# A change to a kernel

A Trainium2 kernel in Tile for eight cores. Each change is traced through the code before it is run; then its result is given, and at the end why.

## The inputs

From the reference program:

~~~python
kernel_name = 'mk_audio_tower_d1_tok_aud1d768_r4_af593a'
~~~

The reference program's inputs, by name, type and shape, before any split over the cores:

~~~text
x: bfloat16 [4, 120000]
L0_tok_cw0: bfloat16 [128, 1, 10]
L0_tok_cb0: bfloat16 [128]
L0_tok_gw0: bfloat16 [128]
L0_tok_gb0: bfloat16 [128]
L0_tok_cw1: bfloat16 [128, 128, 3]
L0_tok_cb1: bfloat16 [128]
L0_tok_gw1: bfloat16 [128]
L0_tok_gb1: bfloat16 [128]
L0_tok_cw2: bfloat16 [128, 128, 3]
L0_tok_cb2: bfloat16 [128]
L0_tok_gw2: bfloat16 [128]
L0_tok_gb2: bfloat16 [128]
L0_tok_cw3: bfloat16 [128, 128, 3]
L0_tok_cb3: bfloat16 [128]
L0_tok_gw3: bfloat16 [128]
L0_tok_gb3: bfloat16 [128]
L0_tok_cw4: bfloat16 [128, 128, 3]
L0_tok_cb4: bfloat16 [128]
L0_tok_gw4: bfloat16 [128]
L0_tok_gb4: bfloat16 [128]
L0_tok_cw5: bfloat16 [128, 128, 2]
L0_tok_cb5: bfloat16 [128]
L0_tok_gw5: bfloat16 [128]
L0_tok_gb5: bfloat16 [128]
L0_tok_pw: bfloat16 [192, 128]
L0_tok_pb: bfloat16 [192]
L0_attn_W_Q: bfloat16 [12, 192, 64]
L0_attn_b_Q: bfloat16 [12, 64]
L0_attn_W_K: bfloat16 [12, 192, 64]
L0_attn_b_K: bfloat16 [12, 64]
L0_attn_W_V: bfloat16 [12, 192, 64]
L0_attn_b_V: bfloat16 [12, 64]
L0_attn_W_O: bfloat16 [12, 64, 192]
L0_attn_b_O: bfloat16 [192]
L0_ffn_gate_w: bfloat16 [192, 8]
L0_ffn_gate_b: bfloat16 [8]
L0_ffn_w1: bfloat16 [8, 192, 768]
L0_ffn_b1: bfloat16 [8, 768]
L0_ffn_w2: bfloat16 [8, 768, 192]
L0_ffn_b2: bfloat16 [8, 192]
~~~

## The kernel

This version passes the check below. Parts that the changes do not touch are left out, as marked.

~~~python
import numpy as np
from concourse import mybir, bass
from concourse.libnrt import PhysicalAddress, get_dma_mask_from_physical
from concourse.replica_groups import logical_to_physical_core_id
F32 = mybir.dt.float32
BF = mybir.dt.bfloat16
F16 = mybir.dt.float16
I32 = mybir.dt.int32
ACT = mybir.ActivationFunctionType
ALU = mybir.AluOpType
AX = mybir.AxisListType.X
G8 = [list(range(8))]
# ... lines 13 to 35 left out
class Pack:
    def __init__(self):
        self.parts, self.at, self.w = [], {}, 0
    def add(self, name, a):
        b = np.zeros((128, a.shape[1]))
        b[: a.shape[0]] = a
        self.at[name] = (self.w, a.shape[0], a.shape[1])
        self.parts.append(b)
        self.w += a.shape[1]
# ... lines 45 to 49 left out
def arms(tc, nc, send):
    for arm in tc.SwitchCoreId([mybir.EngineType.Pool]):
# ... lines 52 to 61 left out
def push(cc, sem, dst, src, route, t, engines=None):
    pa, eng = route(t)
    if engines is not None:
        eng = [e for e in eng if e in engines] if not isinstance(engines, int) else eng[:engines]
    cc.remote_dma(dst, src, remote_sem=sem, pid=pa.pnc, routing_id=pa.rid,
                  dma_engine_mask=sum(1 << e for e in eng))
def kernel(tc, ins, outs):
# ... lines 69 to 71 left out
    V, S, T, Q = nc.vector, nc.scalar, nc.tensor, nc.gpsimd
# ... lines 73 to 128 left out
    import contextlib
    es = contextlib.ExitStack()
    with es:
        sb = es.enter_context(tc.sbuf_pool(name="sb", bufs=1))
        wk = es.enter_context(tc.sbuf_pool(name="wk", bufs=2))
        pm = es.enter_context(tc.psum_pool(name="pm", bufs=1))
# ... lines 135 to 139 left out
        for k, n in enumerate(("cb", "gw", "gb")):
# ... lines 141 to 147 left out
        ones16 = sb.tile([128, 128], BF, name="ones16")
# ... lines 149 to 151 left out
        V.memset(ones16[:], 1.0)
# ... lines 153 to 158 left out
        cc = es.enter_context(tc.collective(
            replica_groups=G8, sems=6,
            shared_outs=[st_r[1][:], st_r[2][:], st_r[3][:], st_r[4][:], Y4[:], prt_r[:], fin[:]]))
        cvs = es.enter_context(contextlib.ExitStack())
        cv = cvs.enter_context(tc.sbuf_pool(name="cv", bufs=1))
# ... lines 164 to 182 left out
        S.activation(wrm[:, 1:2], wrm[:, 0:1], ACT.Gelu_apprx_tanh)
        prm = cv.tile([24, 128], BF, name="prm")
        Q.memset(prm[:], 0.0)
        for L in range(1, 6):
            for k, n in enumerate(("cb", "gw", "gb")):
# ... lines 188 to 203 left out
        rows = sb.tile([1, 384], BF, name="rows")
        nc.sync.dma_start(out=rows[:, 0:192], in_=ins["L0_tok_pb"][None, :])
        nc.sync.dma_start(out=rows[:, 192:384], in_=ins["L0_attn_b_O"][None, :])
# ... lines 207 to 214 left out
        wq = {}
        for n in "QKV":
# ... lines 217 to 223 left out
            wq[n] = (a, b)
# ... lines 225 to 234 left out
        ppre = es.enter_context(contextlib.ExitStack())
        pp = ppre.enter_context(tc.psum_pool(name="pp", bufs=2))
        pd = ppre.enter_context(tc.psum_pool(name="pd", bufs=1))
# ... lines 238 to 245 left out
        pg = pm.tile([120, 126], F32, name="m")
        def mm(o, l, r, st, sp=False):
            T.matmul(o, l, r, start=st, stop=sp, skip_group_check=True)
        def warm(o, n, w=512):
            for _ in range(n):
                mm(o[:, 0:w], ones16[:], wz[:, 0:w], True, True)
        sched = es.enter_context(contextlib.ExitStack())
        sched.enter_context(tc.manual_schedule(engines={mybir.EngineType.PE}))
        pdw = pd.tile([128, 512], F32, name="pdw")
        warm(pdw, 5)
        def gram(k):
            X_ = (XA, XB)[k]
            for i in range(4):
                mm(pg[:, 0:125], X_[0:125, 120 * i:120 * i + 120], X_[0:125, 120 * i:120 * i + 125], k == 0 and i == 0)
                mm(pg[:, 125:126], X_[0:125, 120 * i:120 * i + 120], ones16[0:125, 0:1], False, k == 1 and i == 3)
        XE = [cv.tile([125, 24, 32], BF, name=f"XE{k}") for k in range(2)]
        XT = cv.tile([128, 6, P], BF, name="XT")
        def expand(k, eng):
            a = (XA, XB)[k][0:125, 0:32]
            eng(out=XE[k][:], in_=bass.AP(a.tensor, a.offset, [a.ap[0], [20, 24], [1, 32]]))
# ... lines 266 to 272 left out
        for j in range(4):
            o = cwp[:, j, 5 * j:5 * j + 10]
            Q.tensor_copy(out=bass.AP(o.tensor, o.offset, [o.ap[0], [32, 4], [1, 10]]), in_=cwx[:, 0:10].unsqueeze(1).to_broadcast([128, 4, 10]))
        expand(1, S.copy)
        V.tensor_tensor(out=zz[:], in0=pg[:, 0:125].unsqueeze(1).to_broadcast([120, 2, 125]), in1=Mdo, op=ALU.mult)
        V.tensor_copy(out=R[:, 10:11], in_=pg[:, 125:126])
        V.tensor_reduce(out=R[:, 0:10].rearrange("p (a b) -> p a b", a=2), in_=zz[:].rearrange("p a (j b) -> p a b j", b=5), axis=AX, op=ALU.add)
        V.tensor_copy(out=ucf[:], in_=K32("msk"))
        V.tensor_tensor(out=ucf[:, 0:10], in0=uc[:], in1=K32("msk")[:, 0:10], op=ALU.mult)
        V.tensor_scalar_mul(out=ucn[:], in0=ucf[:, 0:10], scalar1=-1.0)
        V.tensor_copy(out=cwf[:], in_=cwx[:])
# ... lines 284 to 286 left out
        S.copy(out=wta[:], in_=t1[:])
# ... lines 288 to 291 left out
        S.copy(out=wc0[:], in_=t2[:])
# ... lines 293 to 301 left out
        pt1 = pm.tile([11, 11], F32, name="m")
# ... lines 303 to 308 left out
        V.tensor_tensor(out=sg[:, 0:11], in0=pt1[:], in1=K32("csm"), op=ALU.mult)
        V.tensor_scalar_mul(out=sg[:, 11:12], in0=pt1[:, 10:11], scalar1=1.0 / T_L[0])
        px1 = windows(0)
        pv = pm.tile([128, 12], F32, name="m")
# ... lines 313 to 315 left out
        V.tensor_copy(out=ms0[:, 0:1], in_=pv[:, 11:12])
        V.tensor_tensor_reduce(out=jk[:], in0=pv[:, 0:11], in1=cwf[:, 0:11], scale=1.0, scalar=EPS, op0=ALU.mult, op1=ALU.add, accum_out=ms0[:, 1:2])
        S.copy(out=XT[:, 3:6, :], in_=px0[:])
# ... lines 319 to 329 left out
        V.tensor_scalar_mul(out=ngw[:, 0:1], in0=cwf[:, 11:12], scalar1=-1.0)
        V.tensor_tensor(out=cbg[:, 0:1], in0=cwf[:, 10:11], in1=cwf[:, 11:12], op=ALU.mult)
        pst = pm.tile([128, 2], F32, name="m")
        mm(pst[:], K32("G"), ms0[:], True, True)
        def coef(L, pst):
# ... lines 335 to 340 left out
            S.activation(msq[:], pst[:, 0:1], ACT.Square, scale=F_L[L])
# ... lines 342 to 350 left out
        Q.tensor_copy(out=W[0:1, 0, 0:1], in_=A0[0:1, :])
        Q.tensor_copy(out=w1b[0:1, 0, 0:1], in_=A0[0:1, :])
# ... lines 353 to 355 left out
        V.tensor_copy(out=XT[:, 0:3, :], in_=px1[:])
        pwT = sb.tile([128, 192], BF, name="pwT")
        def params():
            t0 = pm.tile([128, 24], BF, name="m")
# ... lines 360 to 369 left out
        one32 = sb.tile([1, 1], F32, name="one32")
        Q.memset(one32[:], 1.0)
        def proj_weights():
            t4 = pm.tile([128, 192], BF, name="m")
            for a in range(2):
                T.transpose(t4[:, 96 * a:96 * a + 96], pw[:, a, :], ident[0:96, 0:96])
            V.tensor_copy(out=pwT[:], in_=t4[:])
            pmn = cv.tile([128, 1], F32, name="pmn")
            V.tensor_reduce(out=pmn[:], in_=pwT[:], axis=AX, op=ALU.add)
            V.tensor_scalar_mul(out=pmn[:], in0=pmn[:], scalar1=1.0 / 192)
            Q.tensor_scalar(out=pwc[:], in0=pwT[:], scalar1=pmn[:], scalar2=None, op0=ALU.subtract)
        def proj_bias():
            bmn = cv.tile([1, 1], F32, name="bmn")
            pbc = cv.tile([1, 192], F32, name="pbc")
            V.tensor_reduce(out=bmn[:], in_=rows[:, 0:192], axis=AX, op=ALU.add)
            V.tensor_scalar_mul(out=bmn[:], in0=bmn[:], scalar1=1.0 / 192)
            Q.tensor_scalar(out=pbc[:], in0=rows[:, 0:192], scalar1=bmn[:], scalar2=None, op0=ALU.subtract)
            t5 = pm.tile([128, 2], F32, name="m")
            mm(t5[:, 0:1], pbc[:, 0:128], one32[:], True)
            mm(t5[0:64, 1:2], pbc[:, 128:192], one32[:], False, True)
# ... lines 390 to 392 left out
        def gate_weights():
            g0 = pm.tile([128, 8], F32, name="m")
            mm(g0[:], ones16[:], gwr[:, 0, :], True)
            mm(g0[:], ones16[0:64, :], gwr[0:64, 1, :], False, True)
# ... lines 397 to 405 left out
        for L in range(2, 6):
            side[3 + L] = lambda L=L: conv_weights(L, lambda: pm.tile([128, 3, 128], BF, name="m"))
        ppre.close()
# ... lines 409 to 420 left out
        def conv_bank(L, py, i0, n):
            src = hs[L - 1]
            if i0 == 0:
                for k, (r, s) in enumerate(taps(L, 0)):
# ... lines 425 to 458 left out
        def pair_stats(L, nslot, wt):
# ... lines 460 to 467 left out
            pst = pm.tile([128, 2], F32, name="m")
# ... lines 469 to 471 left out
        pA = es.enter_context(contextlib.ExitStack())
        pc0 = pA.enter_context(tc.psum_pool(name="pc0", bufs=2))
        py1 = pA.enter_context(tc.psum_pool(name="py1", bufs=3))
        groups = [[23]] + [[2 * k, 2 * k + 1] for k in range(11)] + [[22]]
        pys = {}
        def gelu(out, in_, A, B):
            S.activation(out, in_, ACT.Gelu_apprx_tanh, bias=B[:], scale=A[:])
# ... lines 479 to 485 left out
            pys[m] = py = py1.tile([128, 512], F32, name="py")
# ... lines 487 to 492 left out
        for gi, grp in enumerate(groups):
            pc_ = pc0.tile([128, 2, 512], F32, name="pc")
            for j in range(4):
                for k, b in enumerate(grp):
                    q, g = b // 4, b % 4
                    mm(pc_[:, k, j * P:(j + 1) * P], wc0[32 * g:32 * g + 32, j, :], XT[32 * g:32 * g + 32, q, :], j == 0, j == 3)
            n = len(grp)
            if n == 2:
                gelu_rows(h0, 4 * grp[0], 8, pc_, A0, B0)
            else:
                gelu_rows(h0, 4 * grp[0], 4, pc_[:, 0, :], A0, B0)
            if gi in side:
                side[gi]()
            if gi >= 2:
                l1_bank(gi - 2)
            elif gi == 1:
                warm(py1.tile([128, 512], F32, name="py"), 6)
        l1_bank(11)
        A1, B1 = pair_stats(1, 12, (pc_[:, 0, :], 6))
        Q.tensor_copy(out=W[0:1, 0, 768:769], in_=A1[0:1, :])
        nc.gpsimd.dma_start(out=W[:, :, 768:1920], in_=ins["L0_ffn_w2"].rearrange("e (p a) d -> p e (a d)", a=6))
        for m in (11, 10, 9):
            gelu_rows(hs[1], 4 * m, 4, pys[m], A1, B1)
        for a, n in ((24, 12), (12, 12), (4, 8), (0, 4)):
            gelu(hs[1][:, a:a + n, 0:P], y1[:, a:a + n, :], A1, B1)
        pA.close()
        pB = es.enter_context(contextlib.ExitStack())
        p2 = pB.enter_context(tc.psum_pool(name="p2", bufs=2))
        p1 = pB.enter_context(tc.psum_pool(name="p1", bufs=3))
        def two():
            return p2.tile([128, 2, 512], F32, name="two")
        def one():
            return p1.tile([128, 512], F32, name="one")
        def bank(L, b, py, n=4):
            conv_bank(L, py, n * b, n)
            bank_stats(L, py, n * b, n, b)
            if b == 0:
                kprep(L)
        def pair(L, b, t):
            conv_bank(L, t[:, 1, :], 4 * b + 4, 4)
            conv_bank(L, t[:, 0, :], 4 * b, 4)
            bank_stats(L, t[:, 1, :], 4 * b + 4, 4, b + 1)
            bank_stats(L, t[:, 0, :], 4 * b, 4, b)
        t45, t23, t1, t0 = two(), two(), one(), one()
        pair(2, 4, t45)
        pair(2, 2, t23)
        bank(2, 1, t1)
        bank(2, 0, t0)
        u2 = one()
        A, B = pair_stats(2, 6, (u2, 5))
        gelu_rows(hs[2], 16, 8, t45, A, B)
        gelu_rows(hs[2], 8, 8, t23, A, B)
        gelu_rows(hs[2], 4, 4, t1, A, B)
        gelu_rows(hs[2], 0, 4, t0, A, B)
        bank(3, 2, u2)
        u1, u0 = two(), two()
        bank(3, 1, u1[:, 0, :])
        bank(3, 0, u0[:, 0, :])
        v1, v0 = one(), one()
        A, B = pair_stats(3, 3, (v1, 5))
        gelu_rows(hs[3], 8, 4, u2, A, B)
        gelu_rows(hs[3], 4, 4, u1[:, 0, :], A, B)
        gelu_rows(hs[3], 0, 4, u0[:, 0, :], A, B)
        bank(4, 1, v1, 3)
        bank(4, 0, v0, 3)
        Y4f = Y4[:].rearrange("c s n -> c (s n)")
        for b, v_ in ((1, v1), (0, v0)):
            S.copy(out=Y4f[:, bass.ds(s_act * 756 + 378 * b, 378)], in_=v_[:, 0:378])
        arms(tc, nc, lambda r, route: push(cc, cc.sems[3], Y4[:, r & 1, :], Y4[:, r & 1, :], route, r ^ 1))
        p5 = two()
        A, B = pair_stats(4, 2, (p5[:, 0, :], 5))
        h4 = cv.tile([128, 2, 6 * P], BF, name="h4")
        h4r = h4[:].rearrange("c s (r p) -> c s r p", p=P)
        for s in range(2):
            gelu(h4[:, s, :], Y4[:, s, :], A, B)
            for k in range(2):
                mm(p5[:, s, 0:P], wc[5][:, k, :], h4r[:, s, (5, 0)[k], :], k == 0, k == 1)
            for k in range(2):
                mm(p5[:, s, P:3 * P], wc[5][:, k, :], h4r[:, s, 1 + k:4 + k:2, :], k == 0, k == 1)
        p5r = p5[:, :, 0:3 * P].rearrange("c s (r p) -> c s r p", p=P)
        V.bn_stats(out=bst[5][:, 0, :], in_=p5r[:, 0, :, 0:125])
        V.bn_stats(out=bst[5][:, 1, :], in_=p5r[:, 1, 1:3, 0:125])
        V.bn_stats(out=bst[5][:, 2, :], in_=p5r[:, 1, 0, 0:124])
        so = moments(5, 3, par(5, 0), K1c[:, 5:6])
        pst = pm.tile([128, 2], F32, name="m")
        mm(pst[:], K32("G"), so[:], True, True)
# ... lines 579 to 584 stand in the diff
        cvs.close()
        at = es.enter_context(tc.sbuf_pool(name="at", bufs=1, reuse_waits="tile"))
        pC = es.enter_context(contextlib.ExitStack())
        phc = pC.enter_context(tc.psum_pool(name="phc", bufs=2))
        xTa = at.tile([128, 768], BF, name="xTa")
        xTb = at.tile([65, 768], BF, name="xTb")
        Q.memset(xTa[:, 750:768], 0.0)
        Q.memset(xTb[:], 1.0)
        Q.memset(xTb[:, 750:768], 0.0)
        qT = at.tile([128, 3, 768], BF, name="qT")
        kT = at.tile([128, 3, 768], BF, name="kT")
        va = at.tile([128, 6, 6, 65], BF, name="va")
# ... lines 597 to 603 stand in the diff
        hc = {}
        for s in range(2):
            c = c5[:, 375 * s:375 * s + 375]
            for a, n in ((0, 128), (1, 64)):
                hc[s, a] = h = phc.tile([128, 512], F32, name=f"hc{a}")
                mm(h[0:n, 0:375], pwc[:, 128 * a:128 * a + n], c, True, True)
                if s == 0:
                    V.tensor_scalar(out=xh[0:n, a, :], in0=h[0:n, 0:375], scalar1=pbT[0:n, a:a + 1], scalar2=None, op0=ALU.add)
                    V.tensor_tensor(out=sq[0:n, s, a, :], in0=xh[0:n, a, :], in1=xh[0:n, a, :], op=ALU.mult)
                else:
                    S.activation(sq[0:n, s, a, :], h[0:n, 0:375], ACT.Square, bias=pbT[0:n, a:a + 1])
        for s in range(2):
            ss = phc.tile([128, 512], F32, name="ss")
            mm(ss[:, 0:375], ones16[:], sq[:, s, 0, :], True)
            mm(ss[:, 0:375], ones16[0:64, :], sq[0:64, s, 1, :], False, True)
            S.activation(lnv[:, s, :], ss[:, 0:375], ACT.Ln, bias=epst[:], scale=1.0 / 192)
            S.activation(lnv[:, s, :], lnv[:, s, :], ACT.Exp, scale=-0.5)
# ... lines 621 to 652 stand in the diff
        col = {}
        for pi, pc_ in enumerate(pieces):
            for i, c in pc_:
# ... lines 656 to 683 stand in the diff
                    mm(zp[:, qt, :], pts[:, c:c + 128], va[:, i, h, :], i == 0, i == qt)
            V.reciprocal(out=rca[:, h, :], in_=zp[:, :, 64])
# ... lines 686 to 724 stand in the diff
        bad = at.tile([1, 1], I32, name="bad")
        rcf = rca[:].rearrange("p h q -> p (h q)")
        V.tensor_scalar(out=okf[:], in0=rcf, scalar1=1e-30, scalar2=None, op0=ALU.is_ge)
        V.scalar_tensor_tensor(out=okf[:], in0=rcf, scalar=1e24, in1=okf[:], op0=ALU.is_le, op1=ALU.mult)
        V.tensor_reduce(out=oks[:], in_=okf[:], axis=AX, op=ALU.min)
# ... lines 730 to 741 stand in the diff
                for r in range(3):
                    mm(o(s, r), hlf[:], rows[:, 192:384], r != 1)
            for a in range(3):
                if a == 2 and first:
                    flip(2)
                for s in range(2):
                    for r in range(3):
                        mm(o(s, r), zT[:, a, 375 * s + r:375 * s + r + 373:3], wo[:, a, :], False, a == 2)
            for s in range(2):
# ... lines 751 to 760 stand in the diff
            pb16 = at.tile([128, 768], BF, name="pb16")
            pTt = at.tile([128, 768], BF, name="pTt")
            trm = at.tile([128, 768], F32, name="trm")
            msk = at.tile([128, 1408], BF, name="msk")
            sm = at.tile([128, 4], F32, name="sm")
            nc.sync.dma_start(out=msk[:], in_=caut[:, :])
            zf = z[:].rearrange("p q h m -> p (q h m)")
            vf = va[:].rearrange("p k h m -> p (k h m)")
            qc = at.tile([64, 2, 768], BF, name="qc")
            kc = at.tile([64, 2, 768], BF, name="kc")
            with tc.For_i(0, 3, 1) as t:
                for hh in range(2):
                    for dst, src in ((qc, qT), (kc, kT)):
                        V.tensor_copy(out=dst[:, hh, :], in_=src[64 * hh:64 * hh + 64].rearrange("c t n -> c (t n)")[:, bass.ds(t * 768, 768)])
                with tc.For_i(0, 6, 1) as qt:
# ... lines 776 to 782 stand in the diff
                        V.scalar_tensor_tensor(out=sc[:], in0=trm[:], scalar=1e5, in1=sc[:], op0=ALU.mult, op1=ALU.add)
                        V.tensor_scalar_add(out=sc[:], in0=sc[:], scalar1=-1e5)
                        V.tensor_reduce(out=sm[:, 0:1], in_=sc[:], axis=AX, op=ALU.max)
# ... lines 786 to 792 stand in the diff
                        zp = pm.tile([128, 65], F32, name="m")
                        for i in range(6):
                            mm(zp[:], pTt[:, 128 * i:128 * i + 128], vf[:, bass.ds(t * 130 + (i * 390 + hh * 65), 65)], i == 0, i == 5)
                        V.reciprocal(out=sm[:, 2:3], in_=zp[:, 64:65])
                        V.tensor_scalar(out=zf[:, bass.ds(t * 128 + qt * 384 + o, 64)], in0=zp[:, 0:64], scalar1=sm[:, 2:3], scalar2=None, op0=ALU.mult)
            with tc.For_i(0, 3, 1) as t:
                pt = pm.tile([128, 768], BF, name="m")
                for qt in range(6):
                    T.transpose(pt[:, 128 * qt:128 * qt + 128], zf[:, bass.ds(t * 128 + qt * 384, 128)], ident)
                V.tensor_copy(out=zT[:].rearrange("c t n -> c (t n)")[:, bass.ds(t * 768, 768)], in_=pt[:])
            w_out(False)
        arms(tc, nc, lambda r, route: push(cc, cc.sems[4], prt_r[:], part[:, 1 - (r & 1), :, :], route, r ^ 1))
        x2 = at.tile([125, 3, 192], F32, name="x2")
        x2h = at.tile([125, 3, 192], BF, name="x2h")
        pre = at.tile([125, 3, 192], F32, name="pre")
        V.tensor_tensor(out=pre[:].rearrange("p a d -> p (a d)"), in0=hres[:].rearrange("p a d -> p (a d)"),
                        in1=part[:].rearrange("p s a d -> p (s a d)")[:, bass.ds(s_dve * 576, 576)], op=ALU.add)
        cc.wait_inc(cc.sems[4], 16, acquire=[prt_r[:]])
        pE.close()
        pF = es.enter_context(contextlib.ExitStack())
        pr = pF.enter_context(tc.psum_pool(name="pr", bufs=1))
        b6 = at.tile([125, 3, 6], F32, name="ln2b")
        mv = at.tile([125, 3, 2], F32, name="ln2mv")
        ve = at.tile([125, 3], F32, name="ln2ve")
        rs = at.tile([125, 3], F32, name="ln2rs")
        nm = at.tile([125, 3], F32, name="ln2nm")
        pta = pr.tile([128, 3, 128], BF, name="pta2")
        ptb = pr.tile([64, 3, 128], BF, name="ptb2")
        for r in range(3):
            V.tensor_tensor(out=x2[:, r, :], in0=pre[:, r, :], in1=prt_r[:, r, :], op=ALU.add)
            S.copy(out=x2h[:, r, :], in_=x2[:, r, :])
            V.bn_stats(out=b6[:, r, :], in_=x2[:, r, :])
            T.transpose(pta[:, r, 0:125], x2h[:, r, 0:128], ident[0:125, 0:125])
            T.transpose(ptb[:, r, 0:125], x2h[:, r, 128:192], ident[0:125, 0:125])
        for r in range(3):
            V.bn_aggr(out=mv[:, r, :], in_=b6[:, r, :])
        V.tensor_scalar(out=ve[:], in0=mv[:, :, 1], scalar1=EPS, scalar2=None, op0=ALU.add)
        Q.tensor_tensor(out=rs[:], in0=ve[:], in1=K32("nh")[0:125, 0:3], op=ALU.pow)
        xga = at.tile([128, 3, 125], BF, name="xga")
        xgb = at.tile([64, 3, 125], BF, name="xgb")
        S.copy(out=xga[:], in_=pta[:, :, 0:125])
        V.tensor_copy(out=xgb[:], in_=ptb[:, :, 0:125])
        pl = pr.tile([125, 3, 8], F32, name="pl")
        for r in range(3):
            for k in range(2):
                mm(pl[:, r, :], xga[:, r, :], gwc[:, k, 0, :], k == 0)
                mm(pl[:, r, :], xgb[:, r, :], gwc[0:64, k, 1, :], False, k == 1)
        lg = at.tile([125, 3, 8], F32, name="lg")
        for r in range(3):
            V.scalar_tensor_tensor(out=lg[:, r, :], in0=pl[:, r, :], scalar=rs[:, r:r + 1], in1=gbt[:], op0=ALU.mult, op1=ALU.add)
        mx = at.tile([125, 3], F32, name="mx")
        oh = at.tile([125, 3, 8], F32, name="oh")
        V.tensor_reduce(out=mx[:], in_=lg[:], axis=AX, op=ALU.max)
        V.tensor_tensor(out=oh[:], in0=lg[:], in1=mx[:].unsqueeze(2).to_broadcast([125, 3, 8]), op=ALU.is_equal)
        e8 = K32("e8")[0:125, :].unsqueeze(1).to_broadcast([125, 3, 8])
        V.tensor_tensor(out=oh[:], in0=oh[:], in1=e8, op=ALU.mult)
        V.tensor_reduce(out=mx[:], in_=oh[:], axis=AX, op=ALU.max)
        oh16 = at.tile([125, 3, 8], BF, name="oh16")
        V.tensor_tensor(out=oh16[:], in0=mx[:].unsqueeze(2).to_broadcast([125, 3, 8]), in1=e8, op=ALU.is_equal)
        xm = at.tile([125, 3, 193], BF, name="xm")
        Q.memset(xm[:, :, 192:193], 1.0)
        Q.tensor_tensor(out=nm[:], in0=mv[:, :, 0], in1=rs[:], op=ALU.mult)
        Q.tensor_scalar_mul(out=nm[:], in0=nm[:], scalar1=-1.0)
        for r in range(3):
            S.activation(xm[:, r, 0:192], x2[:, r, :], ACT.Identity, bias=nm[:, r:r + 1], scale=rs[:, r:r + 1])
        prk = pr.tile([128, 4, 8], F32, name="prk")
        for r in range(3):
            mm(prk[:, 3, :], ones16[0:125, :], oh16[:, r, :], r == 0)
        for r in range(3):
            for r2 in range(r):
                mm(prk[0:125, r, :], ones16[0:125, 0:125], oh16[:, r2, :], False)
            mm(prk[0:125, r, :], K16("stri")[0:125, 0:125], oh16[:, r, :], False, True)
        z24 = at.tile([128, 8, 3], F32, name="z24")
        V.tensor_tensor(out=z24[:], in0=prk[:, 3, :].unsqueeze(2).to_broadcast([128, 8, 3]), in1=K32("k128").rearrange("p (e k) -> p e k", k=3), op=ALU.is_gt)
        m24_ = at.tile([128, 8, 24], F32, name="m24_")
        V.tensor_tensor(out=m24_[:], in0=z24[:].rearrange("p e k -> p (e k)").unsqueeze(1).to_broadcast([128, 8, 24]), in1=K32("m24").rearrange("p (e k) -> p e k", k=24), op=ALU.mult)
        off = at.tile([128, 8], F32, name="off")
        V.tensor_reduce(out=off[:], in_=m24_[:], axis=AX, op=ALU.add)
        sl3 = at.tile([125, 3, 8], F32, name="sl3")
        V.tensor_tensor(out=sl3[:], in0=prk[0:125, 0:3, :], in1=off[0:125, :].unsqueeze(1).to_broadcast([125, 3, 8]), op=ALU.add)
        V.tensor_tensor(out=sl3[:], in0=sl3[:], in1=oh16[:], op=ALU.mult)
        slot = at.tile([125, 3], F32, name="slot")
        V.tensor_reduce(out=slot[:], in_=sl3[:], axis=AX, op=ALU.add)
        ebf = at.tile([1, NB, 7], F32, name="ebf")
        V.tensor_tensor(out=ebf[:], in0=off[0:1, 1:8].unsqueeze(1).to_broadcast([1, NB, 7]), in1=K32("b7")[0:1, :].rearrange("p (b k) -> p b k", k=7), op=ALU.is_le)
        eb = at.tile([1, NB], F32, name="eb")
        V.tensor_reduce(out=eb[:], in_=ebf[:], axis=AX, op=ALU.add)
        ebi = at.tile([1, NB], I32, name="ebi")
        V.tensor_copy(out=ebi[:], in_=eb[:])
        nbf = at.tile([1, 1], F32, name="nbf")
        nbi = at.tile([1, 1], I32, name="nbi")
        V.tensor_reduce(out=nbf[:], in_=z24[0:1].rearrange("p e k -> p (e k)"), axis=AX, op=ALU.add)
        V.tensor_copy(out=nbi[:], in_=nbf[:])
        Pm = at.tile([125, 3, NB * 128], BF, name="Pm")
        dg = at.tile([125, 3, 125], F16, name="dg")
        sbc = at.tile([128, 375], F16, name="sbc")
        for r in range(3):
            V.tensor_scalar(out=Pm[:, r, 0:NF * 128], in0=iot[:, 0:NF * 128], scalar1=slot[:, r:r + 1], scalar2=None, op0=ALU.is_equal)
        for r in range(3):
            V.tensor_scalar(out=dg[:, r, :], in0=ident[0:125, 0:125], scalar1=slot[:, r:r + 1], scalar2=None, op0=ALU.mult)
        poh = pr.tile([8, 3, 128], BF, name="poh")
        for r in range(3):
            T.transpose(poh[:, r, 0:125], oh16[:, r, :], ident[0:125, 0:125])
        ohT = at.tile([8, 3, 125], BF, name="ohT")
        S.copy(out=ohT[:], in_=poh[:, :, 0:125])
        pF.close()
        pG = es.enter_context(contextlib.ExitStack())
        phT = pG.enter_context(tc.psum_pool(name="phT", bufs=4))
        pyo = pG.enter_context(tc.psum_pool(name="pyo", bufs=1))
        pfo = pG.enter_context(tc.psum_pool(name="pfo", bufs=1))
        wbp = pG.enter_context(tc.sbuf_pool(name="wbp", bufs=3))
# ... lines 904 to 908 left out
        sG = pG.enter_context(tc.manual_schedule(engines={mybir.EngineType.PE}))
        def out_of(r):
            return pf[:, r // 2, 192 * (r % 2):192 * (r % 2) + 192]
        def gather(b0, n):
            c = slice(128 * b0, 128 * (b0 + n))
            for dst, f0, f1, eng in ((xsa, 0, 128, V.tensor_copy), (xsb, 128, 193, S.copy)):
# ... lines 915 to 918 left out
                eng(out=dst[:, c], in_=px[0:f1 - f0, 0:128 * n])
        hT = {}
        S.activation(wk.tile([1, 2], F32, name="wg")[:], part[0:1, 0, 0, 0:2], ACT.Gelu)
        def up(b):
            ev = nc.vector.value_load(ebi[0:1, b:b + 1], min_val=0, max_val=7)
            wb = wbp.tile([128, 1920], BF, name="wb")
            wbb = wbp.tile([65, 768], BF, name="wbb")
            V.tensor_copy(out=wb[:], in_=W[:].rearrange("p e f -> p (e f)")[:, bass.ds(ev * 1920, 1920)])
            V.tensor_copy(out=wbb[:], in_=w1b[:].rearrange("p e f -> p (e f)")[:, bass.ds(ev * 768, 768)])
            c = slice(128 * b, 128 * b + 128)
            h = wbp.tile([128, 6, 128], BF, name="hT")
            for u in range(2):
                ph = phT.tile([128, 512], F32, name="phT")
                for k in range(3):
                    f = 3 * u + k
                    o = ph[:, 128 * k:128 * k + 128]
                    mm(o, wb[:, f:768:6], xsa[:, c], k == 0)
                    mm(o, wbb[:, f:768:6], xsb[:, c], False, True)
                S.activation(h[:, 3 * u:3 * u + 3, :].rearrange("p a b -> p (a b)"), ph[:, 0:384], ACT.Gelu)
            hT[b] = h, wb
        def down(b):
            h, wb = hT[b]
            py = pyo.tile([128, 192], F32, name="pyo")
            for f in range(6):
                mm(py[:], h[:, f, :], wb[:, 768 + 192 * f:960 + 192 * f], f == 0, f == 5)
            S.copy(out=ys[:, b, :], in_=py[:])
# ... lines 945 to 947 left out
        def token_rows(b0, b1):
            pbc = phT.tile([128, 512], F32, name="phT")
            mm(pbc[:, 0:375], onesh[:], dg[:].rearrange("p a b -> p (a b)"), True, True)
            S.copy(out=sbc[:], in_=pbc[:, 0:375])
# ... lines 952 to 980 left out
        pG.close()
# ... lines 982 to 986 left out
        for r in range(8):
            b, s = r // 2, r % 2
            n = 125 - s
            eng = nc.sync if r % 2 == 0 else nc.scalar
            eng.dma_start(out=out[b, 375 * s:375 * s + 3 * n, :].rearrange("(p t) d -> p (t d)", t=3), in_=fin[0:n, r, :])
        for b in range(4):
            nc.sync.dma_start(out=out[b, 747:749, :].rearrange("t d -> (t d)").unsqueeze(0), in_=fin[124:125, 2 * b + 1, 0:384])
~~~

## The check

Each version is built for the chip and then run in the instruction-level simulator with its race detector on. The run must end, and the outputs must be finite and agree with the reference within bounds. A version can fail by a data race, a semaphore race, a deadlock, NaN or inf, wrong values, a read of memory that it has not written, or a refusal by the build. The simulator fills memory that was never written with NaN and refuses most reads of bytes that still belong to an earlier tile. Tile gives a tile its slot at its first write; tiles of one tag take their slots in the order in which the code first writes them, while other ready work may be reordered; a deadlock over slots is found when the kernel is built.

## Change 1, to the kernel above

~~~diff
--- before.py
+++ after.py
@@ -579,6 +579,8 @@
         A5, B5 = coef(5, pst)
         c5 = sb.tile([128, 750], BF, name="c5")
         c5r = c5[:].rearrange("c (s p r) -> c s r p", s=2, r=3)
+        sact = es.enter_context(contextlib.ExitStack())
+        sact.enter_context(tc.manual_schedule(engines={mybir.EngineType.Activation}))
         gelu(c5r[:, :, 0:2, :], p5r[:, :, 1:3, 0:125], A5, B5)
         gelu(c5r[:, :, 2, :], p5r[:, :, 0, 0:125], A5, B5)
         pB.close()
@@ -597,7 +599,7 @@
         Q.memset(qT[:, :, 750:768], 0.0)
         Q.memset(kT[:, :, 750:768], 0.0)
         Q.memset(va[:, :, :, 64:65], 1.0)
-        S.activation(wk.tile([1, 2], F32, name="wl")[:], one32[:].to_broadcast([1, 2]), ACT.Ln)
+        S.preload_act_table_set("natural_log_exp_and_others")
         sq = at.tile([128, 2, 2, 375], BF, name="sq")
         lnv = at.tile([128, 2, 375], F32, name="lnv")
         xh = at.tile([128, 2, 375], F32, name="xh")
@@ -621,32 +623,30 @@
             for a, n, x_ in ((0, 128, xTa), (1, 64, xTb)):
                 V.scalar_tensor_tensor(out=x_[0:n, 375 * s:375 * s + 375], in0=hc[s, a][0:n, 0:375], scalar=pbT[0:n, a:a + 1], in1=lnv[0:n, s, :], op0=ALU.add, op1=ALU.mult)
         pC.close()
+        pz = es.enter_context(tc.psum_pool(name="pz", bufs=1))
         pD = es.enter_context(contextlib.ExitStack())
         pqk = pD.enter_context(tc.psum_pool(name="pqk", bufs=3))
-        pz = pD.enter_context(tc.psum_pool(name="pz", bufs=1))
+        turn = [0]
+        def bank1(shape, dt=F32):
+            turn[0] ^= 1
+            return pz.tile(shape, dt, name="z") if turn[0] else pm.tile(shape, dt, name="m")
         c5o = at.tile([128, 375], BF, name="c5o")
         hres = at.tile([125, 3, 192], F32, name="hres")
-        def qk(t):
-            for n, dst in (("Q", qT), ("K", kT)):
-                ps = pqk.tile([128, 2, 512], F32, name="ps")
-                wa, wb = wq[n]
-                for s in range(2):
-                    c = slice(375 * s, 375 * s + 375)
-                    mm(ps[:, s, 0:375], wa[:, 2 * t:2 * t + 2, :].rearrange("d h m -> d (h m)"), xTa[:, c], True)
-                    mm(ps[:, s, 0:375], wb[:, 2 * t:2 * t + 2, :].rearrange("d h m -> d (h m)"), xTb[:, c], False, True)
-                o = dst[:, t, 0:750].rearrange("c (s n) -> c s n", s=2)
-                if n == "Q" and t == 0:
-                    S.copy(out=o, in_=ps[:, :, 0:375])
-                else:
-                    V.tensor_copy(out=o, in_=ps[:, :, 0:375])
+        def proj(n, t, s, eng=None):
+            dst = qT if n == "Q" else kT
+            ps = bank1([128, 512])
+            wa, wb = wq[n]
+            c = slice(375 * s, 375 * s + 375)
+            mm(ps[:, 0:375], wa[:, 2 * t:2 * t + 2, :].rearrange("d h m -> d (h m)"), xTa[:, c], True)
+            mm(ps[:, 0:375], wb[:, 2 * t:2 * t + 2, :].rearrange("d h m -> d (h m)"), xTb[:, c], False, True)
+            (eng or V.tensor_copy)(out=dst[:, t, c], in_=ps[:, 0:375])
         def val(t):
-            ps = pqk.tile([128, 2, 512], F32, name="ps")
-            for k in range(2):
-                a, b = wq["V"]
-                c = slice(128 * (t + k), 128 * (t + k) + 128)
-                mm(ps[:, k, 0:384], xTa[:, c], a[:].rearrange("d h m -> d (h m)"), True)
-                mm(ps[:, k, 0:384], xTb[:, c], b[:].rearrange("d h m -> d (h m)"), False, True)
-            V.tensor_copy(out=va[:, t:t + 2, :, 0:64], in_=ps[:, :, 0:384].rearrange("p k (h m) -> p k h m", m=64))
+            ps = bank1([128, 512])
+            a, b = wq["V"]
+            c = slice(128 * t, 128 * t + 128)
+            mm(ps[:, 0:384], xTa[:, c], a[:].rearrange("d h m -> d (h m)"), True)
+            mm(ps[:, 0:384], xTb[:, c], b[:].rearrange("d h m -> d (h m)"), False, True)
+            V.tensor_copy(out=va[:, t, :, 0:64], in_=ps[:, 0:384].rearrange("p (h m) -> p h m", m=64))
         pieces = [[(0, 0), (4, 768)], [(1, 0), (3, 640)], [(2, 0), (5, 512)]]
         base = [0, 1024, 2048]
         widths = [1024, 1024, 640]
@@ -656,28 +656,32 @@
                 col[i] = base[pi] + c
         z = at.tile([128, 6, 6, 64], BF, name="z")
         rca = at.tile([128, 6, 6], F32, name="rca")
-        ptp = pD.enter_context(tc.sbuf_pool(name="ptp", bufs=3))
+        ptp = pD.enter_context(tc.sbuf_pool(name="ptp", bufs=4))
         prob = {}
-        def scores(h):
-            t, o = h // 2, 64 * (h % 2)
-            prob[h] = pts = ptp.tile([128, 2688], BF, name="pts")
-            for pi, pc_ in enumerate(pieces):
-                ps = pqk.tile([128, 2, 512], F32, name="ps")
-                psf = ps[:].rearrange("p a b -> p (a b)")
-                for i, c in pc_:
-                    w = 768 - 128 * i
-                    a = 0
-                    while a < w:
-                        b = min(w, a + 512 - (c + a) % 512)
-                        mm(psf[:, c + a:c + b], kT[o:o + 64, t, 128 * i:128 * i + 128], qT[o:o + 64, t, 128 * i + a:128 * i + b], True, True)
-                        a = b
-                S.activation(pts[:, base[pi]:base[pi] + widths[pi]], psf[:, 0:widths[pi]], ACT.Exp, scale=0.125)
-                for i, c in pc_:
+        def scores(t, pi):
+            pss = []
+            for hh in range(2):
+                if pi == 0:
+                    prob[2 * t + hh] = ptp.tile([128, 2688], BF, name="pts")
+                pss.append(pqk.tile([128, 2, 512], F32, name="ps")[:].rearrange("p a b -> p (a b)"))
+            for i, c in pieces[pi]:
+                w = 768 - 128 * i
+                a = 0
+                while a < w:
+                    b = min(w, a + 512 - (c + a) % 512)
+                    for hh in range(2):
+                        o = 64 * hh
+                        mm(pss[hh][:, c + a:c + b], kT[o:o + 64, t, 128 * i:128 * i + 128], qT[o:o + 64, t, 128 * i + a:128 * i + b], True, True)
+                    a = b
+            for hh in range(2):
+                pts = prob[2 * t + hh]
+                S.activation(pts[:, base[pi]:base[pi] + widths[pi]], pss[hh][:, 0:widths[pi]], ACT.Exp, scale=0.125)
+                for i, c in pieces[pi]:
                     d = pts[:, col[i]:col[i] + 128]
                     Q.tensor_tensor(out=d, in0=d, in1=K16("tri"), op=ALU.mult)
         def weigh(h):
             pts = prob[h]
-            zp = pz.tile([128, 6, 65], F32, name="zp")
+            zp = bank1([128, 512])[:, 0:390].rearrange("p (q m) -> p q m", m=65)
             for qt in range(6):
                 for i in range(qt + 1):
                     c = col[i] + 128 * (qt - i)
@@ -686,39 +690,52 @@
             V.tensor_tensor(out=z[:, :, h, :], in0=zp[:, :, 0:64], in1=rca[:, h, :].unsqueeze(2).to_broadcast([128, 6, 64]), op=ALU.mult)
         zT = at.tile([128, 3, 768], BF, name="zT")
         def flip(a):
-            pt = pm.tile([128, 768], BF, name="m")
+            pt = bank1([128, 768], BF)
             for qt in range(6):
                 T.transpose(pt[:, 128 * qt:128 * qt + 128], z[:, qt, 2 * a:2 * a + 2, :].rearrange("p h m -> p (h m)"), ident)
             V.tensor_copy(out=zT[:, a, :], in_=pt[:])
         def residual():
             V.tensor_copy(out=c5o[:], in_=c5[:, bass.ds(s_dve * 375, 375)])
-            ps = pqk.tile([128, 2, 512], F32, name="ps")
-            for r in range(3):
-                o = ps[0:125, r // 2, 192 * (r % 2):192 * (r % 2) + 192]
-                mm(o, c5o[:, r:r + 373:3], pwT[:], r != 1)
-                mm(o, ones16[0:1, 0:125], rows[:, 0:192], False, True)
-            V.tensor_copy(out=hres[:, 0:2, :], in_=ps[0:125, 0, 0:384].rearrange("p (a d) -> p a d", d=192))
-            V.tensor_copy(out=hres[:, 2, :], in_=ps[0:125, 1, 0:192])
-        qk(0)
-        scores(0)
+            for r0, n in ((0, 2), (2, 1)):
+                ps = bank1([128, 512])
+                for k in range(n):
+                    o = ps[0:125, 192 * k:192 * k + 192]
+                    mm(o, c5o[:, r0 + k:r0 + k + 373:3], pwT[:], k == 0)
+                    mm(o, ones16[0:1, 0:125], rows[:, 0:192], False, True)
+                V.tensor_copy(out=hres[:, r0:r0 + n, :], in_=ps[0:125, 0:192 * n].rearrange("p (a d) -> p a d", d=192))
+        proj("K", 0, 0)
+        proj("Q", 0, 0, S.copy)
+        proj("K", 0, 1)
+        proj("Q", 0, 1, S.copy)
+        scores(0, 0)
         val(0)
+        val(1)
+        scores(0, 1)
         val(2)
+        val(3)
+        scores(0, 2)
         val(4)
-        scores(1)
+        val(5)
+        for n in "KQ":
+            for k in range(2):
+                proj(n, 1, k)
+        scores(1, 0)
         weigh(0)
-        qk(1)
-        scores(2)
+        scores(1, 1)
         weigh(1)
+        scores(1, 2)
+        for n in "KQ":
+            for k in range(2):
+                proj(n, 2, k)
         flip(0)
-        scores(3)
+        scores(2, 0)
         weigh(2)
-        qk(2)
-        scores(4)
+        scores(2, 1)
         weigh(3)
+        scores(2, 2)
         flip(1)
-        scores(5)
+        residual()
         weigh(4)
-        residual()
         weigh(5)
         okf = at.tile([128, 36], F32, name="okf")
         oks = at.tile([128, 1], BF, name="oks")
@@ -730,12 +747,11 @@
         pD.close()
         pE = es.enter_context(contextlib.ExitStack())
         po = pE.enter_context(tc.psum_pool(name="po", bufs=2))
-        psl = pE.enter_context(tc.psum_pool(name="psl", bufs=1))
         hlf = at.tile([1, 125], BF, name="hlf")
         Q.memset(hlf[:], 0.5)
         part = at.tile([125, 2, 3, 192], BF, name="part")
         def w_out(first):
-            phs = [po.tile([125, 2, 512], F32, name="ph2") for _ in range(2)]
+            phs = [po.tile([128, 2, 512], F32, name="ph2")[0:125] for _ in range(2)]
             def o(s, r):
                 return phs[s][:, r // 2, 192 * (r % 2):192 * (r % 2) + 192]
             for s in range(2):
@@ -751,10 +767,11 @@
                 (S.copy if s else V.tensor_copy)(out=part[:, s, 0:2, :], in_=phs[s][:, 0, 0:384].rearrange("p (a d) -> p a d", d=192))
                 (S.copy if s else V.tensor_copy)(out=part[:, s, 2, :], in_=phs[s][:, 1, 0:192])
         w_out(True)
-        pbd = psl.tile([1, 1], F32, name="pl_tr")
+        pbd = pm.tile([1, 1], F32, name="m")
         mm(pbd[:], oks[:], ones16[:, 0:1], True, True)
         V.tensor_scalar(out=bad[:], in0=pbd[:], scalar1=127.5, scalar2=None, op0=ALU.is_lt)
         sched.close()
+        sact.close()
         unsafe = nc.values_load(bad[0:1, 0:1], min_val=0, max_val=1)
         with tc.If(unsafe > 0):
             sc = at.tile([128, 768], F32, name="sc")
@@ -776,7 +793,7 @@
                     V.tensor_copy(out=trm[:], in_=msk[:, bass.ds(640 - 128 * qt, 768)])
                     for hh in range(2):
                         o = 64 * hh
-                        ps = psl.tile([128, 1024], F32, name="psc")
+                        ps = po.tile([128, 2, 512], F32, name="ph2")[:].rearrange("p a b -> p (a b)")
                         for a, b in ((0, 512), (512, 768)):
                             mm(ps[:, a:b], qc[:].rearrange("c t n -> c (t n)")[:, bass.ds(qt * 128 + 768 * hh, 128)], kc[:, hh, a:b], True, True)
                         V.scalar_tensor_tensor(out=sc[:], in0=ps[:, 0:768], scalar=0.125, in1=trm[:], op0=ALU.mult, op1=ALU.mult)
@@ -786,7 +803,7 @@
                         V.tensor_scalar_mul(out=sm[:, 1:2], in0=sm[:, 0:1], scalar1=-1.0)
                         S.activation(pb16[:], sc[:], ACT.Exp, bias=sm[:, 1:2])
                         V.tensor_tensor(out=pb16[:], in0=pb16[:], in1=trm[:], op=ALU.mult)
-                        pt = psl.tile([128, 768], BF, name="pl_tr")
+                        pt = pz.tile([128, 768], BF, name="z")
                         for i in range(6):
                             T.transpose(pt[:, 128 * i:128 * i + 128], pb16[:, 128 * i:128 * i + 128], ident)
                         V.tensor_copy(out=pTt[:], in_=pt[:])
~~~

### Trace

1. The diff, hunk by hunk.
- After `A5, B5 = coef(5, pst)`: a manual schedule for Activation, held in `sact`, opens before the two last `gelu` calls.
- The dummy Ln activation becomes `S.preload_act_table_set("natural_log_exp_and_others")`.
- `pz` moves from `pD` to `es`. `bank1` alternates between `pz` tag "z" and `pm` tag "m". `qk` becomes `proj`, one bank per half, and `val` becomes one bank per block.
- `ptp` goes from 3 to 4 buffers. `scores(t, pi)` handles two heads together with two `pqk` tiles.
- `weigh`, `flip` and `residual` draw from `bank1`. The calling order is rewritten.
- `psl` is dropped. `pbd` goes to `pm`, the fallback `ps` to `po`, the fallback `pt` to `pz`. `ph2` gets 128 partitions and is sliced to 125. `sact.close()` follows `sched.close()`.

2. PSUM in the attention phase. A partition has 8 banks, and PSUM tiles are padded to a bank. `pC.close()` has freed `phc`. `pm` holds tag "m", whose largest tile is now [128, 512] F32, 2048 bytes: 1 bank. `pz` has tag "z", the same size: 1 bank. `pqk` has 3 tiles of [128, 2, 512] F32, 4096 bytes each: 6 banks. The sum is 8, which fits exactly.

3. Does `bank1` deadlock? Odd calls take z, even calls take m. `proj("K",0,0)` takes z and a Vector copy drains it. `proj("Q",0,0,S.copy)` takes m and Activation drains it. `proj("K",0,1)` takes z after that copy. Activation order is the two Q copies, then the Exp of `scores(0,0)`, matching the PE order. No tile of one turn is still needed when its tag comes round: each helper ends with its readers, before the next call. No cycle there.

4. `scores` on `pqk`, 3 slots. `scores(0,0)` first writes slots 0 and 1 with hh = 0, then 1. `scores(0,1)` needs slot 2 and then slot 0, whose reader is the Exp of hh = 0 in the previous call, already earlier in the Activation order. A middle trip such as `scores(1,1)` behaves alike, and `scores(2,2)` is the last. Two matmuls alternate between row groups 0..63 and 64..127, so they may run together. Different row tiles in one bank would collide; `pss[0]` and `pss[1]` are separate tiles with separate banks, which settles that.

5. Matmul pieces per bank. For pi = 0, (0, 0) has w = 768: pieces 0:512 and 512:768. (4, 768) has w = 256: 768:1024. For pi = 1: (1, 0) has w = 640: 0:512, 512:640; (3, 640) has w = 384: 640:1024. For pi = 2: 0:512, then (5, 512) 512:640. None crosses a bank. All start with True and complete at once, so clearing bits harms no sum.

6. `ptp`, 4 slots. Heads 0 and 1 take slots 0 and 1, heads 2 and 3 take 2 and 3 in `scores(1,0)`. Heads 4 and 5 reuse slots 0 and 1 in `scores(2,0)`. `weigh(0)` and `weigh(1)` both stand before it, so the wait can be met. `prob[4]` and `prob[5]` are read by `weigh(4)` and `weigh(5)` after `scores(2,2)`. The growth is 2688 × 2 = 5376 bytes per partition; the SBUF total cannot be formed from the printed lines.

7. Are the operands written before use? `weigh(0)` reads `va[:, 0..5]`: `val(0)` to `val(5)` are all called before it. `scores(1,0)` needs `proj(n,1,k)`, issued just before. `flip(0)` follows `weigh(1)`, `flip(1)` follows `weigh(3)`, and `w_out` calls `flip(2)`. Nothing is missing.

8. `residual`. For r0 = 0, k = 0 starts with True and clears the bank; k = 1 starts with False on columns 192:384, whose bits are then clear, so it overwrites. For r0 = 2 a new bank starts with True. The copy `hres[:, 2:3, :]` from 192 columns matches in shape. The numbers hold.

9. Table preload. The Trainium skill's ScalarE page says this set holds both exp and ln. Whether the builder offers the method under that name is not visible in the printed lines. It writes no data.

10. Phase E. `po` has 2 × 2 = 4 banks, with `pm` and `pz` 6. The fallback `ps` reads `psf`-style through 768 of 1024 columns of a `po` tile, with pieces 0:512 and 512:768 in separate banks. `pt` in `pz` is 1536 bytes. `pbd` in `pm` is one element. All fit.

11. Phase F. `pr` has tags pta2, ptb2, pl, prk and poh, one bank each: 5. With `pm` and `pz` that is 7. It fits.

12. Phase G. Which context closes `pz`? The line is `pz = es.enter_context(tc.psum_pool(name="pz", bufs=1))`, so neither `pD.close()` nor `pE.close()` frees it, and no printed line closes it before `es` ends. The pools here are `phT` with `bufs=4` and a [128, 512] F32 tile: 4 banks. `pyo` takes 1. For `pfo`, `pf` is allocated in left-out lines, but its use is printed: `pf[:, r // 2, 192 * (r % 2):192 * (r % 2) + 192]`. The token rows are r = 0, 1, 2, so r // 2 reaches 1, and the inner extent is at least 384. Two rows of 384 F32 are 3072 bytes, more than a bank. A row of exactly 384 would make r = 2 span elements 384..576, across the bank edge at 512, so the natural shape is [·, 2, 512], as in `ph2`. Either way `pfo` is 2 banks.

13. The sum for phase G: before the change `pm` 1 + `phT` 4 + `pyo` 1 + `pfo` 2 = 8, exactly full. After it `pz` adds 1, giving 9 against 8 banks. The earlier code released `pz` in `pD.close()`, before `pG` opened.

14. The schedule contexts. `sact` opens before `pB.close()` and closes after `sched`; both are separate stacks. Activation instructions between them run in written order, and steps 3 and 4 found that order satisfiable. Nothing further arises.

15. Weighing. Dependencies, slot turns, bank splits and accumulation flags all close. The remaining fault is space: `pz` outlives its phase, and the expert phase is expected to ask for a ninth PSUM bank. That would be met while the kernel is built, before any simulation. The reservation is that the shape of `pf` is inferred from `out_of`, its allocation being left out. The forecast is a refusal by the build for lack of PSUM.

Verdict before the run: the build refuses it (chance of passing: 10 in 100).

### Result

The version was refused by the build.

~~~text
ValueError: Not enough space for pool "pfo" with 4 kb per partition, max_allocated=0 in MemoryType.PSUM. There was 1 banks left
Pool allocated at kernel.py:1044
~~~

## Trying a fix

Step 13 already found this fault. The message's one bank left for "pfo" is 8 less `pm` 1, `pz` 1, `phT` 4 and `pyo` 1; the 4 kb asked for are two banks. A repair can end `pz` after the fallback's `pt` and before `pG`; `pE.close()` is the first such place that keeps the pools nested.

~~~diff
--- before.py
+++ after.py
@@ -624,5 +624,6 @@
                 V.scalar_tensor_tensor(out=x_[0:n, 375 * s:375 * s + 375], in0=hc[s, a][0:n, 0:375], scalar=pbT[0:n, a:a + 1], in1=lnv[0:n, s, :], op0=ALU.add, op1=ALU.mult)
         pC.close()
-        pz = es.enter_context(tc.psum_pool(name="pz", bufs=1))
+        pZ = es.enter_context(contextlib.ExitStack())
+        pz = pZ.enter_context(tc.psum_pool(name="pz", bufs=1))
         pD = es.enter_context(contextlib.ExitStack())
         pqk = pD.enter_context(tc.psum_pool(name="pqk", bufs=3))
@@ -827,4 +828,5 @@
         cc.wait_inc(cc.sems[4], 16, acquire=[prt_r[:]])
         pE.close()
+        pZ.close()
         pF = es.enter_context(contextlib.ExitStack())
         pr = pF.enter_context(tc.psum_pool(name="pr", bufs=1))
~~~

With `pz` gone, `pm` 1, `phT` 4, `pyo` 1 and `pfo` 2 fill exactly 8 banks, and no printed line draws from `pz` or `bank1` after `pE.close()`. `pZ` opens before `pD` and `pE` and closes after both, so nesting holds. What remains is a fault that the refusal hid: the slot orders under two manual schedules, `sched` closing before `sact`, or a race in the fallback. The traced orders look satisfiable, so a pass is likelier than not. Chance of passing: 82 in 100.

The patched version was refused by the build.

~~~text
AssertionError: manual_schedule End marker for region 234 does not pair with the innermost open region Some(3481)
~~~

### A second try, on top of the first

The run shows the first fault gone: the message no longer names "pfo" or its banks, and a fault that it hid now shows. The End marker for region 234 does not pair with the innermost open region, 3481. `sched.enter_context(...)` opens the PE region before `warm(pdw, 5)`; change 1 opens the Activation region, `sact`, later, before the two last `gelu` calls. At the end `sched.close()` comes first, while `sact` is still open. So 234 is likely the PE region and 3481 the Activation region. Step 14 took the two stacks as independent, but the markers must nest. The added `sact.close()` stands one line too late. A repair can end `sact` before `sched`; swapping the two lines keeps both schedules over the same instructions, since nothing stands between them. The only other printed region, `sG`, opens after both are closed and is closed by `pG.close()`.

~~~diff
--- before.py
+++ after.py
@@ -772,6 +772,6 @@
         mm(pbd[:], oks[:], ones16[:, 0:1], True, True)
         V.tensor_scalar(out=bad[:], in0=pbd[:], scalar1=127.5, scalar2=None, op0=ALU.is_lt)
+        sact.close()
         sched.close()
-        sact.close()
         unsafe = nc.values_load(bad[0:1, 0:1], min_val=0, max_val=1)
         with tc.If(unsafe > 0):
~~~

The End markers now come innermost first, Activation and then PE, both before `values_load` and the `If`. Bank totals stay at 8 in phase G. The new exposure is that scheduling now runs for the first time: a cycle between the two fixed orders and the slots of "z", "m", "ps" and "pts" would show only now, as would a race. Steps 3, 4 and 6 found these orders satisfiable, so a pass is likely. Chance of passing: 80 in 100.

The patched version passed the check.

The run confirms both repairs for the check: the first try alone was refused over its region markers, and swapping the two closes then let the version pass; it was not run on a chip. The patch cures both faults and gives up no part of the change. The pass covers the new slot orders, but does not show whether the simulated run entered the fallback under `tc.If`.

## Why change 1 failed

A PSUM pool keeps its banks until the context that holds it closes. The 8 banks of 2 KiB per partition come from the Trainium skill's page on PSUM; the padding to a bank is Tile's allocation rule. Before the change `pD.close()` returned the bank of `pz` ahead of the expert phase.

The second rule is that manual schedule regions pair like brackets: the innermost open one must end first. The build's assertion states it. Before the change no Activation region was open when `sched` closed.

On a chip. The build refuses this version, so no program exists and nothing reaches a chip.

The trace in hindsight. The forecast of a refusal for lack of PSUM was right. Step 12 decided it, by asking which context closes `pz`, and step 13 added up the banks. Step 12 had inferred the size of `pfo` from `out_of`, because the allocation of `pf` is left out, and the message bore it out.

Step 14 closed too easily. The stacks are separate Python objects, but their regions share one nesting, and closing `sched` before `sact` was a second fault that the first refusal hid. Step 15 carried the slip over when it called space the remaining fault. The first try isolates it: with the pool cured and the order unchanged, the build still refused.

Steps 3 and 4 on slot turns were not tested by either refusal. The patched version keeps those turns and passes, so no slot deadlock stands in them.

To carry over. When a change moves a PSUM pool to a longer-lived context, add up the banks of every later phase until that context closes, not only of the phase being edited; and close manual schedule regions in the reverse of the order in which they open.
